# A change to a kernel

A Trainium2 kernel in raw Bass. Each change is traced through the code before it is run; then its result is given, and at the end why.

## The inputs

From the reference program:

~~~python
kernel_name = 'mk_xattn_ffn_d1_seqx_r8_f024b9'
~~~

The reference program's inputs, by name, type and shape:

~~~text
x: float32 [8, 256, 256]
ctx_512: float32 [8, 64, 64]
L0_xattn_Wq: float32 [256, 256]
L0_xattn_Wkv_expand: float32 [512, 64]
L0_xattn_Wout: float32 [256, 256]
L0_ffn_w1: float32 [1024, 256]
L0_ffn_g1: float32 [256]
L0_ffn_w2: float32 [1024, 256]
L0_ffn_g2: float32 [256]
L0_ffn_w3: float32 [256, 1024]
L0_ffn_g3: float32 [1024]
~~~

## The kernel

This version passes the check below. Parts that the changes do not touch are left out, as marked.

~~~python
import concourse.bass as bass
from concourse import mybir
from contextlib import ExitStack
fp32 = mybir.dt.float32
bf16 = mybir.dt.bfloat16
i16 = mybir.dt.int16
fp16 = mybir.dt.float16
ALU = mybir.AluOpType
ACT = mybir.ActivationFunctionType
AX = mybir.AxisListType
P = 128
ROUND = 1.5 * 2.0 ** 23
HALF_STEP = 2.0 ** -24
MASKED = -1.0e35
CLIP = 1e-4
def need(engine, semaphore, value):
    if value > 0:
        engine.wait_ge(semaphore, value)
def build_program(nc, x_d, xT_d, ctxT_d, wqT_d, wkvT_d, woutT_d, w1T_d, g1_d, w2T_d, g2_d, w3T_d, g3_d, out_d):
    B, S, D = x_d.shape
    L = ctxT_d.shape[0]
    SK = ctxT_d.shape[1] // (2 * B)
    H = w1T_d.shape[1]
    NH = 16
    HD = D // NH
    TB = S // P
    DC = D // P
    HC = H // P
    HPC = NH // DC
    PR = HPC // 2
    BD = TB * D
    NT = B * TB
    WN = H * D // P
    stack = ExitStack()
    with stack:
        def sb(name, shape, dt=fp32):
            return stack.enter_context(nc.sbuf_tensor(name, shape, dt))
        def bank(name, columns=512):
            return stack.enter_context(nc.psum_tensor(name, [P, columns], fp32))
        def sem(name):
            return stack.enter_context(nc.semaphore(name))
# ... lines 42 to 46 left out
        wkvT = sb("wkvT", [L, 2 * D])
        ctxT = sb("ctxT", [L, B, 2, SK])
        w_in = sb("w_in", [P, 3 * WN])
# ... lines 50 to 54 left out
        ones = sb("ones", [P, P])
# ... lines 56 to 63 left out
        kT = sb("kT", [P, DC, B * SK])
        v_all = sb("v_all", [P, B, D])
        k_diag = sb("k_diag", [P, 2, DC, PR, SK])
        v_pair = sb("v_pair", [P, 2, 2 * PR, 2, HD])
        neg_half = sb("neg_half", [P, TB])
        ln_bn = sb("ln_bn", [P, B, TB, 6])
        ln_mv = sb("ln_mv", [P, B, TB, 2])
        ln_ve = sb("ln_ve", [P, B, TB])
        ln_rstd = sb("ln_rstd", [P, B, TB])
# ... lines 73 to 75 left out
        probs = sb("probs", [P, TB, NH * SK])
        half_sum = sb("half_sum", [P, TB, NH, SK // 2])
        row_sum = sb("row_sum", [P, TB, NH])
        recip = sb("recip", [P, TB, NH])
# ... lines 80 to 83 left out
        abs_sum = sb("abs_sum", [P, 3])
        w_s = sb("w_s", [P, 3])
        w_tmp = sb("w_tmp", [P, 8, 3])
        w_inv = sb("w_inv", [P, 3])
# ... lines 88 to 94 stand in the diff
        fb_ve = sb("fb_ve", [P, B, TB])
        fb_a = sb("fb_a", [P, B, TB])
        fb_127a = sb("fb_127a", [P, B, TB])
        u = sb("u", [P, 2, TB, 2, D])
        u_max = sb("u_max", [P, B, TB, 2])
        um_x = sb("um_x", [P, B, TB, 2])
        m_x = sb("m_x", [P, B, TB, 2])
        rm_x = sb("rm_x", [P, B, TB, 2])
        qs_x = sb("qs_x", [P, B, TB, 2])
        dq_x = sb("dq_x", [P, B, TB, 2])
        root_x = sb("root_x", [P, B, TB, 2])
        bound_x = sb("bound_x", [P, B, TB, 2])
        q_x = sb("q_x", [P, TB, 2, D], fp16)
        xqT = sb("xqT", [P, NT, 2 * DC, P], fp16)
        gate = w_in[:, 0:2 * H].rearrange("p (t h) -> p t h", t=2)
        c_h = w_in[:, 2 * H:4 * H].rearrange("p (t h) -> p t h", t=2)
# ... lines 111 to 124 left out
        wide = bank("wide", 2048)
        bank4, bank5, bank6, bank7 = bank("bank4"), bank("bank5"), bank("bank6"), bank("bank7")
        halves = (bank6, bank7)
        down_banks = (bank4, bank7)
        GROUPS = ((0, 1), (1, 2), (2, 4), (4, 8))
        x_in = [sem(f"x_in{i}") for i in range(len(GROUPS))]
# ... lines 131 to 143 stand in the diff
        scores_done, max_ready, shifted, probs_ready, half_ready, sums_ready, recip_ready, recip_wide = map(sem, (
            "scores_done", "max_ready", "shifted", "probs_ready", "half_ready", "sums_ready", "recip_ready",
            "recip_wide"))
        sel_sum, sel_ready, rest_ready, parts_ready, maxT_done, maxT_ready = map(sem, (
            "sel_sum", "sel_ready", "rest_ready", "parts_ready", "maxT_done", "maxT_ready"))
        pT_done, pT_ready, pv_done, rT_done, rT_ready, attnT_ready, wo_done, res_done = map(sem, (
# ... lines 150 to 156 stand in the diff
            "um_scaled", "mx_ready", "rmx_ready", "qsx_ready", "dqx_ready", "rootx_ready", "boundx_ready"))
        qx_ready = sem("qx_ready")
        xqT_landed = (sem("xqT_landed_even"), sem("xqT_landed_odd"))
        up1_done, up2_done, gate_ready, hh_ready, sq_ready, c_ready, last_c_ready, cm_ready = map(sem, (
            "up1_done", "up2_done", "gate_ready", "hh_ready", "sq_ready", "c_ready", "last_c_ready", "cm_ready"))
        bound_ready, ms_ready, r_ready, rmh_ready, qsh_ready, dqh_ready = map(sem, (
            "bound_ready", "ms_ready", "r_ready", "rmh_ready", "qsh_ready", "dqh_ready"))
        qh_ready, down_done, y_ready = map(sem, ("qh_ready", "down_done", "y_ready"))
        hT_landed = (sem("hT_landed_even"), sem("hT_landed_odd"))
        stored = (sem("stored_even"), sem("stored_odd"))
        def top_half(ap):
            return ap.bitcast(bf16).rearrange("p (n two) -> p n two", two=2)[:, :, 1]
        def live(b):
            return 0 <= b < B
# ... lines 171 to 176 left out
        with nc.Block() as block:
            @block.sync
            def _(sp):
                def load_x(i):
                    first, end = GROUPS[i]
                    sp.dma_start(x_sb[:, first * BD:end * BD].rearrange("p (n d) -> p n d", d=D),
                                 x_d[first:end].rearrange("b (t p) d -> p (b t) d", p=P)).then_inc(x_in[i], 16)
                def load_xT(i):
                    first, end = GROUPS[i]
                    sp.dma_start(xT[:, :, first * S:end * S],
                                 xT_d[:, first * S:end * S].rearrange("(c p) n -> p c n", p=P)).then_inc(xT_in[i], 16)
                def load_w(i, w):
# ... lines 189 to 196 stand in the diff
                sp.dma_start(woutT[:], woutT_d.rearrange("(c p) o -> p c o", p=P)).then_inc(wout_ld, 16)
                load_xT(2)
                load_x(2)
                load_w(1, w2T_d)
                load_w(2, w3T_d)
                sp.dma_start(g12[:, 0, :], g1_d.partition_broadcast(P)).then_inc(g12_ld, 16)
                sp.dma_start(g12[:, 1, :], g2_d.partition_broadcast(P)).then_inc(g12_ld, 16)
                load_xT(3)
                load_x(3)
                sp.dma_start(g3b[:], g3_d.partition_broadcast(P)).then_inc(g3_ld, 16)
                def tokens_T(b):
                    need(sp, qx_ready, 2 * b + 2)
                    sp.dma_start_transpose(xqT[:, b * TB:(b + 1) * TB, :, :].rearrange("p t n k -> p (t n) k"),
                                           q_x[:].rearrange("p t w d -> p (t w d)")).then_inc(xqT_landed[b % 2], 16)
                def hidden_T(T, t):
                    sp.wait_ge(qh_ready, T + 1)
                    need(sp, down_done, T - 1)
                    sp.dma_start_transpose(hT[:, t, :, :], q_h[:, t, :]).then_inc(hT_landed[t], 16)
                def store(T, t):
                    sp.wait_ge(y_ready, T + 1)
# ... lines 217 to 229 left out
                for t in range(TB):
                    sp.wait_ge(stored[t], 16 * B)
            @block.gpsimd
            def _(pool):
                g = nc.gpsimd
                g.memset(ones[:], 1.0).then_inc(warm_set, 1)
# ... lines 236 to 254 left out
                g.tensor_tensor(out=head_in[:], in0=head_of[:, 0:PR], in1=head_of[:, PR:HPC],
                                op=ALU.add).then_inc(sel_in_set, 1)
                g.affine_select(out=ident_h[:], in_=ident_h[:], compare_op=ALU.is_equal, fill=0.0, base=0,
                                pattern=[[-1, P]], channel_multiplier=1).then_inc(mask_set, 1)
                g.affine_select(out=ident_s[:], in_=ident_s[:], compare_op=ALU.is_equal, fill=0.0, base=-SK,
                                pattern=[[-1, P]], channel_multiplier=1).then_inc(mask_set, 1)
                g.affine_select(out=mask_h[:], in_=mask_h[:], compare_op=ALU.is_ge, fill=MASKED, base=0,
                                pattern=[[0, HPC], [-1, SK]], channel_multiplier=1).then_inc(mask_set, 1)
                g.affine_select(out=mask_s[:], in_=mask_s[:], compare_op=ALU.is_ge, fill=MASKED, base=-SK,
                                pattern=[[0, HPC], [-1, SK]], channel_multiplier=1).then_inc(mask_set, 1)
                g.affine_select(out=key_half[:, 0:1], in_=key_half[:, 0:1], compare_op=ALU.is_ge, fill=0.0,
                                base=SK - 1, pattern=[[0, 1]], channel_multiplier=-1)
                g.affine_select(out=key_half[:, 1:2], in_=key_half[:, 1:2], compare_op=ALU.is_ge, fill=0.0,
                                base=-SK, pattern=[[0, 1]], channel_multiplier=1).then_inc(small_set, 1)
                def keys(b):
                    need(pool, scores_done, 2 * (b - 1))
                    n = 1 if b == 0 else DC
                    g.tensor_tensor(
                        out=k_diag[:, b % 2, 0:n, :, :],
                        in0=kT[:, 0:n, b * SK:(b + 1) * SK].unsqueeze(2).to_broadcast([P, n, PR, SK]),
# ... lines 275 to 291 stand in the diff
                        need(pool, probs_ready, 2 * b + t + 1)
                        e = probs[:, t, :].rearrange("p (n h k) -> p n h k", h=2, k=SK // 2)
                        last = g.tensor_tensor(out=half_sum[:, t, :, :], in0=e[:, :, 0, :], in1=e[:, :, 1, :],
                                               op=ALU.add)
                    last.then_inc(half_ready, 1)
                def factor(b):
                    need(pool, b_stats, b + 1)
                    g.tensor_scalar(fb_ve[:, b, :], fb_mv[:, b, :, 1], 1.0 + 1e-8, 1e-13, ALU.mult,
                                    ALU.add).then_inc(b_ve, 1)
                    need(pool, b_ve, b + 1)
                    g.tensor_tensor(out=fb_a[:, b, :], in0=fb_ve[:, b, :], in1=neg_half[:], op=ALU.pow).then_inc(b_a, 1)
                    need(pool, b_a, b + 1)
                    g.tensor_scalar(fb_127a[:, b, :], fb_a[:, b, :], 127 * HALF_STEP, None, ALU.mult).then_inc(b_127a, 1)
                def token_scales(b):
                    need(pool, u_max_ready, b + 1)
                    g.tensor_tensor(out=um_x[:, b, :, :], in0=u_max[:, b, :, :],
                                    in1=fb_a[:, b, :].unsqueeze(2).to_broadcast([P, TB, 2]),
                                    op=ALU.mult).then_inc(um_scaled, 1)
                    need(pool, um_scaled, b + 1)
                    g.tensor_scalar(m_x[:, b, :, :], um_x[:, b, :, :], CLIP, None, ALU.max).then_inc(mx_ready, 1)
                def token_quant_scales(b):
                    need(pool, b_127a, b + 1)
                    need(pool, rmx_ready, b + 1)
                    g.tensor_tensor(out=qs_x[:, b, :, :], in0=rm_x[:, b, :, :],
                                    in1=fb_127a[:, b, :].unsqueeze(2).to_broadcast([P, TB, 2]),
                                    op=ALU.mult).then_inc(qsx_ready, 1)
                def product_scales(b, n):
                    need(pool, mx_ready, b + n)
                    some = slice(b, b + n)
                    g.tensor_tensor(out=dq_x[:, some, :, :].rearrange("p b t w -> p (b t) w"),
                                    in0=m_x[:, some, :, :].rearrange("p b t w -> p (b t) w"),
                                    in1=w_ath[:, 0:2].unsqueeze(1).to_broadcast([P, n * TB, 2]),
# ... lines 324 to 327 left out
                                    None, ALU.mult).then_inc(rootx_ready, n)
                    g.tensor_tensor(out=bound_x[:, some, :, :].rearrange("p b t k -> p (b t) k"),
                                    in0=dq_x[:, some, :, 1:2].rearrange("p b t w -> p (b t) w").to_broadcast(
# ... lines 331 to 368 stand in the diff
                    iteration(j)
                product_scales(4, 2)
                def gained(T, t):
# ... lines 372 to 374 left out
                def scales(T, t, b):
                    now = slice(t, t + 1)
                    need(pool, sq_ready, T + 1)
                    g.tensor_scalar(ms_h[:, now], sum_sq[:, now], 1e-8, None, ALU.add).then_inc(ms_ready, 1)
                    need(pool, ms_ready, T + 1)
                    g.tensor_tensor(out=r_h[:, now], in0=ms_h[:, now], in1=neg_half[:, 0:1],
                                    op=ALU.pow).then_inc(r_ready, 1)
# ... lines 382 to 384 left out
                    g.tensor_tensor(out=bound_h[:, t, :], in0=r_h[:, now].to_broadcast([P, 2]), in1=bound_x[:, b, t, :],
                                    op=ALU.mult).then_inc(bound_ready, 1)
                pool.wait_ge(g3_ld, 16)
# ... lines 388 to 406 left out
            def _(pe):
                def transpose(out, in_, n=P):
                    return nc.tensor.matmul(out, in_, ident[0:n, 0:n], is_transpose=True, start=True, stop=True)
                def keep_warm(n):
                    for _ in range(n):
                        nc.tensor.matmul(wide[:, 512:512 + P], ones[:], ones[:], start=True, stop=True)
                def values_of(b):
                    for n in range(2):
# ... lines 415 to 420 stand in the diff
                        need(pe, qT_ready, b)
                    for kc in range(DC):
                        last = nc.tensor.matmul(bank5[:, oc * S:(oc + 1) * S], wqT[:, kc, oc * P:(oc + 1) * P],
                                                xT[:, kc, b * S:(b + 1) * S], start=(kc == 0), stop=(kc == DC - 1))
                    last.then_inc(q_done, 1)
                def scores(b):
                    need(pe, probs_ready, 2 * b)
                    for h, (to_token, mask) in enumerate(((ident_h, mask_h), (ident_s, mask_s))):
                        rows = slice(h * SK, (h + 1) * SK)
                        nc.tensor.matmul(wide[:, h * 512:(h + 1) * 512], to_token[rows, :], mask[rows, :, :],
# ... lines 431 to 435 left out
                    for t in range(TB):
                        for c in range(DC):
                            for h in range(2):
                                rows = slice(h * SK, (h + 1) * SK)
                                n = (t * 2 + h) * 512 + c * PR * SK
                                last = nc.tensor.matmul(wide[:, n:n + PR * SK], qT[rows, c, t * P:(t + 1) * P],
                                                        k_diag[rows, b % 2, c, :, :], start=(t == 1 and c == 0),
                                                        stop=True, skip_group_check=True)
                        last.then_inc(scores_done, 1)
                def maxima_T(b):
                    need(pe, parts_ready, b + 1)
                    need(pe, qT_ready, b + 1)
                    parts = max_part[:].rearrange("p i q n -> p (i q n)")
                    nc.tensor.matmul((bank5 if b else bank6)[:].bitcast(bf16)[:, 0:P], top_half(parts), ident_h[:],
                                     is_transpose=True, start=True, stop=True).then_inc(maxT_done, 1)
                def subtract_maxima(b):
                    need(pe, maxT_ready, b + 1)
                    for i in range(4):
                        rows = slice(32 * i, 32 * i + 32)
                        last = nc.tensor.matmul(wide[:, i * 512:(i + 1) * 512], maxT[rows, :], neg_sel[rows, :, :],
                                                start=False, stop=True, skip_group_check=True)
                    last.then_inc(shifted, 1)
                def recip_T(b):
                    need(pe, recip_wide, b + 1)
                    need(pe, res_done, b)
                    for c in range(DC):
                        for t in range(TB):
                            last = transpose(bank4[:, c * S + t * P:c * S + (t + 1) * P], recip_w[:, t, c * P:(c + 1) * P])
                    last.then_inc(rT_done, 1)
                def probs_T(b, t):
                    need(pe, probs_ready, 2 * b + t + 1)
                    for c in range(2):
                        need(pe, pT_ready, 4 * b + 2 * t + c - 1)
                        for i in range(PR):
                            n = c * PR + i
                            last = transpose(halves[c][:, i * P:(i + 1) * P], probs[:, t, n * P:(n + 1) * P])
                        last.then_inc(pT_done, 1)
                def weigh(b):
# ... lines 474 to 476 left out
                    for c in range(DC):
                        for r in range(PR):
                            last = nc.tensor.matmul(bank4[32 * r:32 * r + 32, c * S:(c + 1) * S],
                                                    v_pair[:, b % 2, c * PR + r, :, :], probsT[:, c * PR + r, :],
                                                    start=True, stop=True)
                    last.then_inc(pv_done, 1)
                def project(b):
                    need(pe, attnT_ready, b + 1)
                    for t in range(TB):
                        for c in range(DC):
                            last = nc.tensor.matmul(bank4[:, t * D:(t + 1) * D], attnT[:, c, t * P:(t + 1) * P],
                                                    woutT[:, c, :], start=(c == 0), stop=(c == DC - 1))
                    last.then_inc(wo_done, 1)
# ... lines 490 to 492 left out
                pe.wait_ge(wq_ld, 16)
                for kc in range(DC):
                    last = nc.tensor.matmul(wide[:, 0:D], mean_w[:], wq_in[:, kc, :], start=(kc == 0),
                                            stop=(kc == DC - 1))
                last.then_inc(mean_done, 1)
                keep_warm(4)
# ... lines 499 to 531 stand in the diff
                    maxima_T(j + 1)
                    recip_T(j)
                    subtract_maxima(j + 1)
                    if live(j + 2):
                        query(j + 2, 0)
# ... lines 537 to 548 stand in the diff
                    if w == 0:
                        need(pe, xqT_landed[T // TB % 2], 16 * (T // TB // 2 + 1))
                        need(pe, gate_ready, T)
                    else:
                        need(pe, hh_ready, T)
                    for n in range(H // 512):
                        for c in range(DC):
                            cols = w * WN + c * H + n * 512
                            last = nc.tensor.matmul(wide[:, (w * 2 + n) * 512:(w * 2 + n + 1) * 512],
                                                    xqT[:, T, w * DC + c, :], wT[:, cols:cols + 512],
                                                    start=(c == 0), stop=(c == DC - 1))
                    last.then_inc((up1_done, up2_done)[w], 1)
                def down(T, t):
                    need(pe, hT_landed[t], 16 * (T // TB + 1))
                    if T == 0:
                        need(pe, res_done, B)
                    need(pe, y_ready, T - 1)
                    w_cols = wT[:, 2 * WN:3 * WN].rearrange("p (n o) -> p n o", o=D)
                    for n in range(HC):
# ... lines 568 to 574 stand in the diff
                probs_T(7, 0)
                probs_T(7, 1)
                recip_T(7)
# ... lines 578 to 590 left out
            def _(act):
                a = nc.scalar
                def query_copy(b):
# ... lines 594 to 603 stand in the diff
                        a.copy(probsT[:, c * PR:(c + 1) * PR, t * P:(t + 1) * P],
                               halves[c][:].rearrange("p (n s) -> p n s", s=P)).then_inc(pT_ready, 1)
                def recip_widen(b):
                    need(act, recip_ready, b + 1)
                    need(act, rT_done, b)
                    a.copy(recip_w[:].rearrange("p t (n d) -> p (t n) d", d=HD),
                           recip[:].rearrange("p t n -> p (t n)").unsqueeze(2).to_broadcast(
                               [P, TB * NH, HD])).then_inc(recip_wide, 1)
                def recip_T_copy(b):
                    need(act, rT_done, b + 1)
                    a.copy(recipT[:].rearrange("p c s -> p (c s)"), bank4[:]).then_inc(rT_ready, 1)
                def exponentials(b):
                    need(act, shifted, b + 1)
                    need(act, rstd_done, b + 1)
                    need(act, half_ready, b)
                    for t in range(TB):
                        need(act, pT_done, 4 * b - 2 + 2 * t)
                        a.activation(probs[:, t, :], wide[:, t * 1024:(t + 1) * 1024], ACT.Exp,
                                     scale=ln_rstd[:, b, t:t + 1]).then_inc(probs_ready, 1)
                def abs_sums(i):
                    act.wait_ge(w_ld[i], 16)
                    a.activation(wT[:, i * WN:(i + 1) * WN], w_in[:, i * WN:(i + 1) * WN], ACT.Abs,
# ... lines 626 to 633 stand in the diff
                    if b:
                        act.wait_ge(xqT_landed[(b - 1) % 2], 16 * ((b - 1) // 2 + 1))
                    for t in range(TB):
                        for w in range(2):
                            last = a.activation(q_x[:, t, w, :], u[:, b % 2, t, w, :], ACT.Identity,
                                                scale=qs_x[:, b, t, w:w + 1])
                        last.then_inc(qx_ready, 1)
# ... lines 641 to 669 stand in the diff
                for j in range(B - 1):
                    iteration(j)
                def silu(T, t, b):
                    need(act, up1_done, T + 1)
                    need(act, dqx_ready, b + 1)
                    if T == 0:
                        act.wait_ge(tanh_ready, 3)
                    need(act, hh_ready, T - 1)
                    a.activation(gate[:, t, :], wide[:, 0:H], ACT.Silu,
# ... lines 679 to 710 left out
            def _(dve):
                v = nc.vector
                def measure(b):
                    dve.wait_ge(x_in[group(b)], 16)
                    for t in range(TB):
                        v.bn_stats(ln_bn[:, b, t, :], x_tile(b, t)).then_inc(bn_done, 1)
                def aggregate(b):
                    need(dve, bn_done, 2 * b + 2)
                    for t in range(TB):
                        last = v.bn_aggr(ln_mv[:, b, t, :], ln_bn[:, b, t, :])
                    last.then_inc(stats_done, 1)
                def by_head(ap, t):
                    return ap[:].rearrange("p (t n k) -> p t n k", t=TB, k=SK)[:, t, :, :]
# ... lines 724 to 726 left out
                def maximum(b, t):
                    need(dve, scores_done, 2 * b + t + 1)
                    need(dve, maxT_done, b)
                    v.tensor_reduce(out=max_part[:, 2 * t:2 * t + 2, 0, :],
                                    in_=by_head(wide, t).rearrange("p (g n) k -> p g n k", g=2), op=ALU.max,
                                    axis=AX.X).then_inc(max_ready, 1)
                def split_maxima(b):
                    need(dve, max_ready, 2 * b + 2)
                    v.tensor_tensor(max_part[:, :, 1, :], max_part[:, :, 0, :], top_halves(0),
                                    ALU.subtract).then_inc(rest_ready, 1)
                    need(dve, rest_ready, b + 1)
                    v.tensor_tensor(max_part[:, :, 2, :], max_part[:, :, 1, :], top_halves(1),
                                    ALU.subtract).then_inc(parts_ready, 1)
                def maxima_T_copy(b):
# ... lines 741 to 748 stand in the diff
                    v.reciprocal(recip[:], row_sum[:]).then_inc(recip_ready, 1)
                def divide(b):
                    need(dve, pv_done, b + 1)
                    need(dve, rT_ready, b + 1)
                    v.tensor_tensor(attnT[:].rearrange("p c s -> p (c s)"), bank4[:],
                                    recipT[:].rearrange("p c s -> p (c s)"), ALU.mult).then_inc(attnT_ready, 1)
                def residual(b):
                    need(dve, wo_done, b + 1)
                    cols = slice(b * BD, (b + 1) * BD)
                    v.tensor_tensor(x_sb[:, cols], bank4[:], x_sb[:, cols], ALU.add).then_inc(res_done, 1)
# ... lines 759 to 762 left out
                def aggregate_sum(b):
                    need(dve, b_bn, 2 * b + 2)
                    for t in range(TB):
                        last = v.bn_aggr(fb_mv[:, b, t, :], fb_bn[:, b, t, :])
                    last.then_inc(b_stats, 1)
                def centre_gain(b):
                    need(dve, b_stats, b + 1)
                    need(dve, qx_ready, 2 * (b - 1))
                    for t in range(TB):
                        last = v.scalar_tensor_tensor(
                            out=u[:, b % 2, t, :, :], in0=x_tile(b, t).unsqueeze(1).to_broadcast([P, 2, D]),
                            scalar=fb_mv[:, b, t, 0:1], in1=g12[:], op0=ALU.subtract, op1=ALU.mult)
                    last.then_inc(u_ready, 1)
                def token_max(b):
                    need(dve, u_ready, b + 1)
                    v.tensor_reduce(out=u_max[:, b, :, :], in_=u[:, b % 2, :, :, :], op=ALU.max, axis=AX.X,
                                    apply_absolute_value=True).then_inc(u_max_ready, 1)
# ... lines 780 to 789 stand in the diff
                    instruction.then_inc(ws_step, 1)
                    dve.wait_ge(ws_step, steps[0])
                sq, poly, one_minus, log, diff, small = (w_tmp[:, n, :] for n in range(6))
                def weight_means():
                    dve.wait_ge(wsum_done, 1)
                    step(v.tensor_scalar(w_s[:], bank7[:, 0:3], 1.0 / (H * D), None, ALU.mult))
                    step(v.tensor_scalar(w_inv[:], w_s[:], 1e-8, None, ALU.add))
                    v.reciprocal(w_inv[:], w_inv[:]).then_inc(inv_ready, 1)
                def series():
                    step(v.tensor_tensor(sq, w_s[:], w_s[:], ALU.mult))
                    step(v.tensor_scalar(poly, sq, 1.0 / 13, None, ALU.mult))
                    for n in (11, 9, 7, 5, 3):
                        step(v.scalar_tensor_tensor(out=poly, in0=poly, scalar=1.0 / n, in1=sq, op0=ALU.add,
                                                    op1=ALU.mult))
                    step(v.scalar_tensor_tensor(out=poly, in0=poly, scalar=1.0, in1=w_s[:], op0=ALU.add, op1=ALU.mult))
                def log_input():
                    step(v.tensor_scalar(one_minus, w_s[:], -1.0, 1.0, ALU.mult, ALU.add))
                    step(v.reciprocal(one_minus, one_minus))
# ... lines 808 to 810 left out
                def log_branch():
                    dve.wait_ge(ln_out, 1)
                    step(v.tensor_scalar(log, w_ln[:], 0.5, None, ALU.mult))
                    step(v.tensor_tensor(diff, poly, log, ALU.subtract))
                    step(v.tensor_tensor(diff, diff, small, ALU.mult))
                    step(v.tensor_tensor(w_ath[:], log, diff, ALU.add))
                    v.tensor_scalar(w_ath[:], w_ath[:], 1.0 / 127 / HALF_STEP, None, ALU.mult).then_inc(ath_ready, 1)
                    dve.wait_ge(ath_ready, 1)
                    v.tensor_scalar(w_down[:, 1:2], w_ath[:, 2:3], 1.0, None, ALU.mult).then_inc(w_down_ready, 1)
                    v.tensor_scalar(w_down[:, 2:3], w_ath[:, 2:3], CLIP, None, ALU.mult).then_inc(w_down_ready, 1)
                dve.wait_ge(ident_set, 1)
                v.tensor_reduce(
                    out=row_sel[:], in_=ident[:].rearrange("p (i q n) -> p n i q", i=4, q=4)[:, :, :, 0:3],
                    op=ALU.add, axis=AX.XY).then_inc(sel_sum, 1)
                dve.wait_ge(mean_done, 1)
                v.scalar_tensor_tensor(
                    out=wqT[:], in0=wq_in[:], scalar=float(HD) ** -0.5,
# ... lines 828 to 864 stand in the diff
                    if j >= 1:
                        if j == 1:
                            dve.wait_ge(g12_ld, 32)
                        measure_sum(j - 1)
                        aggregate_sum(j - 1)
# ... lines 870 to 890 stand in the diff
                    need(dve, gate_ready, T + 1)
                    need(dve, up2_done, T + 1)
                    v.tensor_tensor(hh[:, t, :], gate[:, t, :], wide[:, H:2 * H], ALU.mult).then_inc(hh_ready, 1)
# ... lines 894 to 897 left out
                def hidden_max(T, t):
# ... lines 899 to 902 left out
                    v.tensor_reduce(out=c_max[:, t:t + 1], in_=c_h[:, t, :], op=ALU.max, axis=AX.X,
                                    apply_absolute_value=True).then_inc(cm_ready, 1)
                def hidden_scale(T, t):
                    one = slice(t, t + 1)
                    need(dve, cm_ready, T + 1)
                    v.reciprocal(rm_h[:, one], c_max[:, one]).then_inc(rmh_ready, 1)
# ... lines 909 to 914 left out
                def finish(T, t, b):
# ... lines 916 to 918 left out
                    v.scalar_tensor_tensor(out=y[:, t, :], in0=down_banks[t][:, 0:D], scalar=dq_h[:, T % 4:T % 4 + 1],
                                           in1=x_sb[:, T * D:(T + 1) * D], op0=ALU.mult,
                                           op1=ALU.add).then_inc(y_ready, 1)
# ... lines 922 to 956 left out
def laid_out(inputs):
    import numpy as np
    arrays = {name: np.asarray(inputs[name]) for name in _INS}
    D = arrays["x"].shape[-1]
    hd = D // 16
    rows = np.arange(D).reshape(2, 2, 4, hd).transpose(1, 0, 2, 3).reshape(D)
    wkv, ctx = arrays["L0_xattn_Wkv_expand"], arrays["ctx_512"]
# ... lines 964 to 988 left out
~~~

## The check

Each version is built for the chip and then run in the instruction-level simulator with its race detector on. The run must end, and the outputs must be finite and agree with the reference within bounds. A version can fail by a data race, a semaphore race, a deadlock, NaN or inf, wrong values, a read of memory that it has not written, or a refusal by the build. The simulator fills memory that was never written with NaN and refuses most reads of bytes that still belong to an earlier tile.

## Change 1, to the kernel above

~~~diff
--- before.py
+++ after.py
@@ -88,7 +88,7 @@
         w_ln = sb("w_ln", [P, 3])
         w_ath = sb("w_ath", [P, 3])
         w_down = sb("w_down", [P, 3])
-        w_tanh = sb("w_tanh", [P, WN])
+        w_int = sb("w_int", [P, 2, WN], i16)
         wT = sb("wT", [P, 3 * WN], bf16)
         fb_bn = sb("fb_bn", [P, B, TB, 6])
         fb_mv = sb("fb_mv", [P, B, TB, 2])
@@ -131,13 +131,13 @@
         xT_in = [sem(f"xT_in{i}") for i in range(len(GROUPS))]
         def group(b):
             return next(i for i, (first, end) in enumerate(GROUPS) if first <= b < end)
-        wq_ld, ctx_ld, wkv_ld, wout_ld, g12_ld, g3_ld = map(sem, (
-            "wq_ld", "ctx_ld", "wkv_ld", "wout_ld", "g12_ld", "g3_ld"))
+        wq_ld, ctx_ld, rest_ld, wkv_ld, wout_ld, g12_ld, g3_ld = map(sem, (
+            "wq_ld", "ctx_ld", "rest_ld", "wkv_ld", "wout_ld", "g12_ld", "g3_ld"))
         w_ld = [sem(f"w{i}_ld") for i in (1, 2, 3)]
         ones_set, warm_set, mean_set, ident_set, mask_set, sel_in_set, small_set, const_set = map(sem, (
             "ones_set", "warm_set", "mean_set", "ident_set", "mask_set", "sel_in_set", "small_set", "const_set"))
-        mean_done, wqT_set, kT_done, kT0_set, kT1_set, v_done, v_early, v_late = map(sem, (
-            "mean_done", "wqT_set", "kT_done", "kT0_set", "kT1_set", "v_done", "v_early", "v_late"))
+        mean_done, wqT_set, kT_done, kT0_set, kT1_set, kT2_set, kT3_set, v_done, v_ready = map(sem, (
+            "mean_done", "wqT_set", "kT_done", "kT0_set", "kT1_set", "kT2_set", "kT3_set", "v_done", "v_ready"))
         bn_done, stats_done, ve_done, rstd_done = map(sem, ("bn_done", "stats_done", "ve_done", "rstd_done"))
         q_done, qT_ready, kp_ready, kp0_ready, vp_ready = map(sem, (
             "q_done", "qT_ready", "kp_ready", "kp0_ready", "vp_ready"))
@@ -150,7 +150,8 @@
             "pT_done", "pT_ready", "pv_done", "rT_done", "rT_ready", "attnT_ready", "wo_done", "res_done"))
         abs_done, wsum_done, ws_step, inv_ready, ln_in, ln_out, ath_ready, w_down_ready = map(sem, (
             "abs_done", "wsum_done", "ws_step", "inv_ready", "ln_in", "ln_out", "ath_ready", "w_down_ready"))
-        tanh_ready, tern_ready = map(sem, ("tanh_ready", "tern_ready"))
+        tanh_ready = sem("tanh_ready")
+        tern_ld = [sem(f"tern{i}_ld") for i in (1, 2, 3)]
         b_bn, b_stats, b_ve, b_a, b_127a, u_ready, u_max_ready = map(sem, (
             "b_bn", "b_stats", "b_ve", "b_a", "b_127a", "u_ready", "u_max_ready"))
         um_scaled, mx_ready, rmx_ready, qsx_ready, dqx_ready, rootx_ready, boundx_ready = map(sem, (
@@ -189,8 +190,11 @@
                     sp.dma_start(w_in[:, i * WN:(i + 1) * WN].rearrange("p (c h) -> p c h", h=w.shape[1]),
                                  w.rearrange("(c p) h -> p c h", p=P)).then_inc(w_ld[i], 16)
                 sp.dma_start(wkvT[:], wkvT_d).then_inc(wkv_ld, 16)
-                sp.dma_start(ctxT[:].rearrange("l b n k -> l (b n k)"), ctxT_d).then_inc(ctx_ld, 16)
+                early = 4 * SK
+                ctx = ctxT[:].rearrange("l b n k -> l (b n k)")
+                sp.dma_start(ctx[:, 0:early], ctxT_d[:, 0:early]).then_inc(ctx_ld, 16)
                 load_x(0)
+                sp.dma_start(ctx[:, early:], ctxT_d[:, early:]).then_inc(rest_ld, 16)
                 load_xT(1)
                 load_x(1)
                 load_w(0, w1T_d)
@@ -275,17 +279,19 @@
                         in1=head_in[:].unsqueeze(1).unsqueeze(3).to_broadcast([P, n, PR, SK]),
                         op=ALU.mult).then_inc(kp_ready, 1)
                 def values(b):
+                    need(pool, v_ready, b // 2 + 1)
                     need(pool, pv_done, b - 1)
                     g.tensor_tensor(
                         out=v_pair[:, b % 2, :, :, :], in0=v_all[:, b, :].rearrange("p (n h d) -> p n h d", h=2, d=HD),
                         in1=key_half[:].unsqueeze(1).unsqueeze(3).to_broadcast([P, 2 * PR, 2, HD]),
                         op=ALU.mult).then_inc(vp_ready, 1)
-                def norm(b):
-                    need(pool, stats_done, b + 1)
-                    g.tensor_scalar(ln_ve[:, b, :], ln_mv[:, b, :, 1], 1e-5, None, ALU.add).then_inc(ve_done, 1)
-                    need(pool, ve_done, b + 1)
-                    g.tensor_tensor(out=ln_rstd[:, b, :], in0=ln_ve[:, b, :], in1=neg_half[:],
-                                    op=ALU.pow).then_inc(rstd_done, 1)
+                def norm(b, n):
+                    need(pool, stats_done, b + n)
+                    g.tensor_scalar(ln_ve[:, b:b + n, :], ln_mv[:, b:b + n, :, 1], 1e-5, None, ALU.add).then_inc(ve_done, n)
+                    need(pool, ve_done, b + n)
+                    g.tensor_tensor(out=ln_rstd[:, b:b + n, :], in0=ln_ve[:, b:b + n, :],
+                                    in1=neg_half[:].unsqueeze(1).to_broadcast([P, n, TB]),
+                                    op=ALU.pow).then_inc(rstd_done, n)
                 def half_sums(b):
                     need(pool, sums_ready, b)
                     for t in range(TB):
@@ -331,38 +337,41 @@
                                         [P, n * TB, 2]),
                                     in1=w_down[:, 0:2].unsqueeze(1).to_broadcast([P, n * TB, 2]),
                                     op=ALU.mult).then_inc(boundx_ready, n)
+                def ternary(i):
+                    need(pool, tanh_ready, i + 1)
+                    pool.dma_start(wT[:, i * WN:(i + 1) * WN], w_int[:, i % 2, :]).then_inc(tern_ld[i], 16)
                 pool.wait_ge(sel_in_set, 1)
                 pool.wait_ge(kT0_set, 1)
                 keys(0)
-                norm(0)
+                norm(0, 1)
                 pool.wait_ge(small_set, 2)
                 pool.wait_ge(kT1_set, 1)
                 keys(1)
-                pool.wait_ge(v_early, 1)
+                g.memset(w_down[:, 0:1], 127 / CLIP * HALF_STEP).then_inc(const_set, 1)
+                norm(1, 1)
                 values(0)
-                values(1)
-                g.memset(w_down[:, 0:1], 127 / CLIP * HALF_STEP).then_inc(const_set, 1)
-                norm(1)
-                half_sums(0)
                 def iteration(j):
                     if j >= 2:
                         token_quant_scales(j - 2)
+                    if j == 0:
+                        pool.wait_ge(kT2_set, 1)
+                        pool.wait_ge(kT3_set, 1)
                     if live(j + 2):
                         keys(j + 2)
+                    values(j + 1)
                     if j >= 1:
-                        if j == 1:
-                            pool.wait_ge(v_early, 2)
-                        if j == 3:
-                            pool.wait_ge(v_late, 2)
-                        values(j + 1)
                         factor(j - 1)
+                    if 2 <= j < 5:
+                        ternary(j - 2)
                     if j == B - 2:
                         pool.wait_ge(w_down_ready, 2)
                         pool.wait_ge(const_set, 1)
                         product_scales(0, 4)
                     half_sums(j + 1)
-                    if live(j + 2):
-                        norm(j + 2)
+                    if j == 0:
+                        norm(2, 2)
+                    if j == 1:
+                        norm(4, 4)
                     if j >= 1:
                         token_scales(j - 1)
                 for j in range(B - 1):
@@ -415,6 +424,9 @@
                         last = nc.tensor.matmul((bank4 if b % 4 == 0 else bank7)[:, n * D:(n + 1) * D],
                                                 ctxT[:, b + n, :, :], wkvT[:, D:2 * D], start=True, stop=True)
                     last.then_inc(v_done, 1)
+                def keys_rest(c, bank_):
+                    nc.tensor.matmul(bank_[:, 0:(B - 2) * SK], wkvT[:, c * P:(c + 1) * P],
+                                     ctxT[:, 2:B, 0, :], start=True, stop=True).then_inc(kT_done, 1)
                 def query(b, oc):
                     if oc == 0:
                         pe.wait_ge(xT_in[group(b)], 16)
@@ -499,33 +511,37 @@
                 pe.wait_ge(wkv_ld, 16)
                 pe.wait_ge(ctx_ld, 16)
                 for c in range(DC):
-                    last = nc.tensor.matmul(wide[:, (2 + c) * 512:(3 + c) * 512], wkvT[:, c * P:(c + 1) * P],
-                                            ctxT[:, :, 0, :], start=True, stop=True)
-                    last.then_inc(kT_done, 1)
+                    nc.tensor.matmul(wide[:, (2 + c) * 512:(2 + c) * 512 + 2 * SK], wkvT[:, c * P:(c + 1) * P],
+                                     ctxT[:, 0:2, 0, :], start=True, stop=True).then_inc(kT_done, 1)
                 pe.wait_ge(wqT_set, 1)
                 for oc in range(DC):
                     query(0, oc)
-                values_of(0)
+                pe.wait_ge(rest_ld, 16)
+                keys_rest(0, bank6)
                 pe.wait_ge(mask_set, 4)
                 pe.wait_ge(kT0_set, 1)
                 pe.wait_ge(kT1_set, 1)
                 scores(0)
+                query(1, 0)
+                query(1, 1)
+                keys_rest(1, bank7)
+                pe.wait_ge(sel_ready, 1)
+                pe.wait_ge(kT2_set, 1)
+                maxima_T(0)
+                values_of(0)
+                subtract_maxima(0)
+                pe.wait_ge(kT3_set, 1)
                 values_of(2)
-                query(1, 0)
-                pe.wait_ge(sel_ready, 1)
-                maxima_T(0)
-                pe.wait_ge(v_early, 1)
+                pe.wait_ge(v_ready, 1)
                 values_of(4)
-                subtract_maxima(0)
-                query(1, 1)
-                pe.wait_ge(v_early, 2)
+                pe.wait_ge(v_ready, 2)
                 values_of(6)
                 pe.wait_ge(ident_set, 1)
                 def iteration(j):
                     scores(j + 1)
                     if j == 0:
-                        pe.wait_ge(v_late, 2)
-                    if j == 2:
+                        pe.wait_ge(v_ready, 4)
+                    if j == 1:
                         pe.wait_ge(inv_ready, 1)
                     probs_T(j, 0)
                     probs_T(j, 1)
@@ -537,12 +553,12 @@
                     weigh(j)
                     if live(j + 2):
                         query(j + 2, 1)
-                    if j == 1:
-                        pe.wait_ge(abs_done, 3)
-                        nc.tensor.matmul(bank7[:, 0:3], ones[:], abs_sum[:], start=True, stop=True).then_inc(wsum_done, 1)
                     if j == 0:
                         pe.wait_ge(wout_ld, 16)
                     project(j)
+                    if j == 0:
+                        pe.wait_ge(abs_done, 3)
+                        nc.tensor.matmul(bank7[:, 0:3], ones[:], abs_sum[:], start=True, stop=True).then_inc(wsum_done, 1)
                 for j in range(B - 1):
                     iteration(j)
                 def up(T, w):
@@ -568,7 +584,8 @@
                         last = nc.tensor.matmul(down_banks[t][:, 0:D], hT[:, t, n, :], w_cols[:, n, :],
                                                 start=(n == 0), stop=(n == HC - 1))
                     last.then_inc(down_done, 1)
-                pe.wait_ge(tern_ready, 3)
+                for i in range(3):
+                    pe.wait_ge(tern_ld[i], 16)
                 need(pe, probs_ready, 2 * B)
                 up(0, 0)
                 up(0, 1)
@@ -594,10 +611,6 @@
                     need(act, q_done, DC * (b + 1))
                     need(act, scores_done, 2 * b)
                     a.copy(qT[:].rearrange("p c s -> p (c s)"), bank5[:]).then_inc(qT_ready, 1)
-                def values_copy(b):
-                    act.wait_ge(v_done, b // 2 + 1)
-                    a.copy(v_all[:, b:b + 2, :].rearrange("p b d -> p (b d)"),
-                           (bank4 if b % 4 == 0 else bank7)[:]).then_inc(v_late, 1)
                 def probs_T_copy(b, t):
                     for c in range(2):
                         need(act, pT_done, 4 * b + 2 * t + c + 1)
@@ -626,8 +639,9 @@
                                  accum_out=abs_sum[:, i:i + 1]).then_inc(abs_done, 1)
                 def weight_tanh(i):
                     act.wait_ge(inv_ready, 1)
-                    need(act, tern_ready, i)
-                    a.activation(w_tanh[:], w_in[:, i * WN:(i + 1) * WN], ACT.Tanh,
+                    if i == 2:
+                        act.wait_ge(tern_ld[0], 16)
+                    a.activation(w_int[:, i % 2, :], w_in[:, i * WN:(i + 1) * WN], ACT.Tanh,
                                  scale=w_inv[:, i:i + 1]).then_inc(tanh_ready, 1)
                 def quantise(b):
                     need(act, qsx_ready, b + 1)
@@ -641,29 +655,29 @@
                 act.dma_start(wq_in[:], wqT_d.rearrange("(c p) o -> p c o", p=P)).then_inc(wq_ld, 16)
                 act.dma_start(xT[:, :, 0:S], xT_d[:, 0:S].rearrange("(c p) n -> p c n", p=P)).then_inc(xT_in[0], 16)
                 act.wait_ge(kT_done, 2)
-                a.copy(kT[:, 1, :], wide[:, 1536:2048]).then_inc(kT1_set, 1)
+                a.copy(kT[:, 1, 0:2 * SK], wide[:, 1536:1536 + 2 * SK]).then_inc(kT1_set, 1)
                 query_copy(0)
+                query_copy(1)
+                act.wait_ge(kT_done, 4)
+                a.copy(kT[:, 1, 2 * SK:B * SK], bank7[:, 0:(B - 2) * SK]).then_inc(kT3_set, 1)
+                exponentials(0)
                 abs_sums(0)
-                query_copy(1)
-                values_copy(4)
-                exponentials(0)
-                values_copy(6)
                 abs_sums(1)
                 def iteration(j):
                     recip_widen(j)
-                    if j >= 2:
-                        quantise(j - 2)
                     probs_T_copy(j, 0)
                     probs_T_copy(j, 1)
                     recip_T_copy(j)
                     exponentials(j + 1)
                     if live(j + 2):
                         query_copy(j + 2)
+                    if j >= 2:
+                        quantise(j - 2)
                     if j == 0:
                         abs_sums(2)
-                    if 2 <= j < 5:
-                        weight_tanh(j - 2)
-                    if j == 5:
+                    if 1 <= j < 4:
+                        weight_tanh(j - 1)
+                    if j == 4:
                         act.wait_ge(ln_in, 1)
                         a.activation(w_ln[:], w_ln[:], ACT.Ln).then_inc(ln_out, 1)
                         a.activation(warm_exp[:], ln_rstd[:, 0, 0:1], ACT.Exp)
@@ -741,8 +755,17 @@
                     need(dve, maxT_done, b + 1)
                     need(dve, shifted, b)
                     v.tensor_copy(maxT[:].bitcast(fp32), (bank5 if b else bank6)[:, 0:P // 2]).then_inc(maxT_ready, 1)
+                def first_sums():
+                    for t in range(TB):
+                        need(dve, probs_ready, t + 1)
+                        last = v.tensor_reduce(out=row_sum[:, t, :],
+                                               in_=probs[:, t, :].rearrange("p (n k) -> p n k", k=SK), op=ALU.add,
+                                               axis=AX.X)
+                    last.then_inc(sums_ready, 1)
+                    dve.wait_ge(sums_ready, 1)
+                    v.reciprocal(recip[:], row_sum[:]).then_inc(recip_ready, 1)
                 def sums(b):
-                    need(dve, half_ready, b + 1)
+                    need(dve, half_ready, b)
                     v.tensor_reduce(out=row_sum[:], in_=half_sum[:], op=ALU.add, axis=AX.X).then_inc(sums_ready, 1)
                     need(dve, sums_ready, b + 1)
                     need(dve, recip_wide, b)
@@ -780,10 +803,6 @@
                 def token_recip(b):
                     need(dve, mx_ready, b + 1)
                     v.reciprocal(rm_x[:, b, :, :], m_x[:, b, :, :]).then_inc(rmx_ready, 1)
-                def ternary(i):
-                    need(dve, tanh_ready, i + 1)
-                    v.tensor_scalar(wT[:, i * WN:(i + 1) * WN], w_tanh[:], ROUND, ROUND, ALU.add,
-                                    ALU.subtract).then_inc(tern_ready, 1)
                 steps = [0]
                 def step(instruction):
                     steps[0] += 1
@@ -828,37 +847,41 @@
                     in1=wide[:, 0:D].unsqueeze(1).to_broadcast([P, DC, D]), op0=ALU.mult,
                     op1=ALU.subtract).then_inc(wqT_set, 1)
                 dve.wait_ge(kT_done, 1)
-                v.tensor_copy(kT[:, 0, :], wide[:, 1024:1536]).then_inc(kT0_set, 1)
-                measure(0)
-                aggregate(0)
+                v.tensor_copy(kT[:, 0, 0:2 * SK], wide[:, 1024:1024 + 2 * SK]).then_inc(kT0_set, 1)
                 dve.wait_ge(sel_in_set, 1)
                 dve.wait_ge(kT1_set, 1)
                 v.tensor_tensor(k_diag[:, 0, 1, :, :], kT[:, 1, 0:SK].unsqueeze(1).to_broadcast([P, PR, SK]),
                                 head_in[:].unsqueeze(2).to_broadcast([P, PR, SK]), ALU.mult).then_inc(kp0_ready, 1)
+                measure(0)
+                aggregate(0)
+                dve.wait_ge(kT_done, 3)
+                v.tensor_copy(kT[:, 0, 2 * SK:B * SK], bank6[:, 0:(B - 2) * SK]).then_inc(kT2_set, 1)
                 dve.wait_ge(sel_sum, 1)
                 v.tensor_scalar(neg_sel[:], row_sel[:].unsqueeze(2).to_broadcast([P, HPC, SK]), -1.0, None,
                                 ALU.mult).then_inc(sel_ready, 1)
                 def values_copy(b):
                     dve.wait_ge(v_done, b // 2 + 1)
                     v.tensor_copy(v_all[:, b:b + 2, :].rearrange("p b d -> p (b d)"),
-                                  (bank4 if b % 4 == 0 else bank7)[:]).then_inc(v_early, 1)
-                values_copy(0)
+                                  (bank4 if b % 4 == 0 else bank7)[:]).then_inc(v_ready, 1)
                 dve.wait_ge(small_set, 1)
                 maximum(0, 0)
                 maximum(0, 1)
                 split_maxima(0)
-                values_copy(2)
                 maxima_T_copy(0)
+                values_copy(0)
                 measure(1)
                 aggregate(1)
-                sums(0)
+                values_copy(2)
+                first_sums()
+                values_copy(4)
+                values_copy(6)
                 def iteration(j):
+                    if j == 1:
+                        weight_means()
                     if j >= 2:
                         token_recip(j - 2)
                     if j >= 1:
                         residual(j - 1)
-                    if j == 6:
-                        log_branch()
                     maximum(j + 1, 0)
                     maximum(j + 1, 1)
                     split_maxima(j + 1)
@@ -870,21 +893,23 @@
                     maxima_T_copy(j + 1)
                     if j >= 1:
                         centre_gain(j - 1)
-                    if live(j + 2):
-                        measure(j + 2)
-                        aggregate(j + 2)
+                        token_max(j - 1)
+                    if j == 0:
+                        for b in range(2, 4):
+                            measure(b)
+                            aggregate(b)
                     divide(j)
-                    if 3 <= j < 6:
-                        ternary(j - 3)
-                    if j >= 1:
-                        token_max(j - 1)
-                    sums(j + 1)
-                    if j == 1:
-                        weight_means()
+                    if j == 0:
+                        for b in range(4, B):
+                            measure(b)
+                            aggregate(b)
                     if j == 2:
                         series()
                     if j == 3:
                         log_input()
+                    if j == 5:
+                        log_branch()
+                    sums(j + 1)
                 for j in range(B - 1):
                     iteration(j)
                 def gated(T, t):
~~~

### Trace

1. Inventory of the diff, in order.
- `w_tanh` [P, WN] fp32 becomes `w_int` [P, 2, WN] i16.
- Semaphores: `rest_ld`, `kT2_set`, `kT3_set`, `v_ready`, `tern_ld[3]` added; `v_early`, `v_late`, `tern_ready` removed.
- SP: the ctxT load is split at column 4*SK.
- Pool: `values` waits on `v_ready`; `norm` takes n; `ternary` becomes a casting DMA; `half_sums(0)` is gone; the prologue and iteration are reordered.
- PE: kT comes in pieces (wide, bank6, bank7); values_of, query and wsum matmul are moved.
- ACT: `values_copy` removed, kT copy split, quantise moved, tanh one iteration earlier into i16.
- DVE: `first_sums` added; `sums(b)` waits `half_ready, b`; `ternary` removed; the measures are batched; weight_means and log_branch moved.

2. Shapes. `rows = slice(h * SK, (h + 1) * SK)` on two halves gives SK=64; `kT[:, 1, :]` equals 512 columns, so B=8. D=256 follows from bank4 holding t*D for two t, and H=1024 from `wide[:, H:2 * H]`. WN=2048. `w_tanh` was 8192 bytes and `w_int` is 2*2048*2 = 8192 bytes, so space does not grow.

3. Split context load. Columns 0 to 255 of ctx are b=0,1 with both halves. The first key matmuls read `ctxT[:, 0:2, 0, :]` after `ctx_ld` 16. `keys_rest` reads `ctxT[:, 2:B, 0, :]` after `pe.wait_ge(rest_ld, 16)`. `values_of(0)` reads b=0,1 and values_of(2) onward reads later ones, after the same wait. Each byte has landed.

4. kT banks. Does anything overwrite bank6 or bank7 before its copy? keys_rest(0) fills 384 columns of bank6; maxima_T(0) writes bank6 after `pe.wait_ge(kT2_set, 1)`. keys_rest(1) fills bank7; values_of(2) writes bank7 after `pe.wait_ge(kT3_set, 1)`. scores(0) overwrites wide banks 2 and 3 after kT0_set and kT1_set. All three are separated by semaphores. On the reading side, Pool keys(2) onward follow kT2_set and kT3_set in iteration 0; keys(1) needs only columns 64 to 127, held by the first copies.

5. values. values_copy(0) drains bank4 (v_ready 1) before values_of(4); values_copy(2) drains bank7 (v_ready 2) before values_of(6). PE iteration 0 waits v_ready 4 before probs_T writes bank7. Pool values(b) waits b//2+1: b=0 → 1, b=3 → 2, b=7 → 4, matching the copies. One DVE queue makes all increments, in order.

6. Can the prologue advance? PE scores(0) leads to DVE maximum(0, 0/1), split_maxima(0), PE maxima_T(0), DVE maxima_T_copy(0), PE subtract_maxima(0). ACT: query_copy(0), query_copy(1) (scores_done 2, q_done 4), kT3 copy after kT_done 4, exponentials(0) with shifted 1, rstd_done 1 from norm(0, 1), and `need(act, half_ready, 0)`, which is no wait. probs_ready reaches 2. DVE first_sums then runs, giving sums_ready 1 and recip_ready 1, followed by values_copy(4) and (6). The prologue completes.

7. The count of `half_ready` has changed, so each waiter needs a check. Its printed producer is `last.then_inc(half_ready, 1)` in Pool `half_sums(b)`. Before, half_sums(0) ran in the prologue and half_sums(b) produced value b+1. Now the first call is half_sums(1) in Pool iteration 0, producing value 1. first_sums increments sums_ready and recip_ready only. Waiters:
- DVE sums(b): `need(dve, half_ready, b)`, b=1 → 1, adjusted to the new count.
- ACT exponentials(b): `need(act, half_ready, b)`. No hunk touches this function. The hunk headers agree: after the one at 594→611 that drops four lines, the offset is 13, and the next one at 626→639 is also 13, so nothing between them changed.

8. Following exponentials(1) by hand. ACT iteration 0: recip_widen(0) (recip_ready 1), two probs_T_copy, recip_T_copy(0), then exponentials(1). Its waits before the loop are shifted 2, rstd_done 2 and half_ready 1. PE can supply shifted 2: scores(1) needs probs_ready 2, and subtract_maxima(1) needs maxT_ready 2, both reachable. rstd_done 2 comes from Pool norm(1, 1). half_ready 1 needs half_sums(1), whose first wait is `need(pool, probs_ready, 2 * b + t + 1)` = 3. probs_ready stands at 2; value 3 is produced only by the first activation inside exponentials(1). ACT waits for Pool and Pool waits for ACT.

9. Could another increment break the circle? Pool's calls are all in the diff: prologue keys, norm, values, then iteration 0 with keys(2), values(1), half_sums(1). Earlier calls do not touch half_ready. Some lines are left out, and nothing printed suggests a half_ready increment there. The stall leaves DVE at sums(1), since `need(dve, half_ready, 1)` also fails, and PE at `pe.wait_ge(abs_done, 3)`, because abs_sums(2) follows exponentials(1) on ACT. Nothing progresses.

10. Remaining places. The cast i16 → bf16 DMA is issued from Pool, which the Trainium skill's DMA page requires for a cast. `w_int` slot 0 is reused by weight_tanh(2) after `tern_ld[0]` 16; PE waits each tern_ld at 16 on its own semaphore. The wsum matmul writes bank7 in j=0, DVE reads it in weight_means at j=1, and PE holds probs_T(1, 0) with inv_ready at j=1. Batched norm(2, 2) waits stats_done 4 and norm(4, 4) waits 8, both produced in DVE iteration 0. These later places would be in order but are mostly not reached.

11. Weighing. No race or unwritten read appears before the stall; kT, bank6, bank7 and v_all are all guarded. The circle between `need(act, half_ready, b)` at b=1 and `probs_ready` 3 in half_sums(1) exists on every schedule. The forecast is a hang in the first iteration, with ACT, Pool, DVE and PE all blocked.

Verdict before the run: it deadlocks (chance of passing: 3 in 100).

### Result

The version deadlocked.

~~~text
DeadlockException: Deadlock detected!
simulate(): machine quiescent with 16 timeline(s) still parked — deadlock:
  Core 0: ACT waits for PL, PL waits for ACT.
  Core 0: ACT is stuck at I-1577 (EventSemaphore, just before kernel.py:634): half_ready (Sem148) is 0 and must be >= 1. PL I-222 (TensorTensor, kernel.py:300) would add 1, but comes 1 instruction after I-220, where PL is stuck; 6 more instructions would add to it.
  Core 0: PL is stuck at I-220 (TensorTensor, kernel.py:300): probs_ready (Sem147) is 2 and must be >= 3. ACT I-1578 (Activation, kernel.py:634) would add 1, but comes 1 instruction after I-1577, where ACT is stuck; 13 more instructions would add to it.
  Core 0: SP is stuck at I-70 (DmaTransposeAnt, kernel.py:213): qx_ready (Sem192) is 0 and must be >= 2. ACT I-1636 (Activation, kernel.py:652) would add 1, but comes 34 instructions after I-1577, where ACT is stuck; 15 more 
~~~

## Trying a fix

Step 8 found this circle: ACT waits for `half_ready` 1 (it is 0), PL for `probs_ready` 3 (it is 2). A repair must lower the count by one in `exponentials`, since `half_sums(b - 1)` now brings `half_ready` to `b - 1`; `recip_ready` already covers `first_sums`.

~~~diff
--- before.py
+++ after.py
@@ -629,5 +629,5 @@
                     need(act, shifted, b + 1)
                     need(act, rstd_done, b + 1)
-                    need(act, half_ready, b)
+                    need(act, half_ready, b - 1)
                     for t in range(TB):
                         need(act, pT_done, 4 * b - 2 + 2 * t)
~~~

`exponentials(1)` no longer waits for `half_sums(1)`, and `recip_widen(0)` already places it after the reads of `first_sums`. For b of 2 and more, count b - 1 means `half_sums(b - 1)` has read `probs`; the next increment needs exponentials of b first, so no semaphore race arises. What remains is what the hang hid: rounding of tanh into `w_int`, the casting DMA, bank7 around the moved weight sum, and left-out waits. The printed counts for these agree. Chance of passing: 88 in 100.

The patched version passed the check.

The pass confirms that lowering the count in `exponentials` frees the first iteration, and that the batched norms, the casting DMA and the moved weight sum pass the check behind it; it was not run on a chip. The patch cures the fault and takes back no part of the change. Lowering the count is not the only repair: restoring `half_sums(0)` in the prologue would also supply the count. `sums(b)` would then have to wait for b + 1 again, since its wait for b would be met before `half_sums(b)` had run, and part of the change would be taken back.

## Why change 1 failed

A wait needs an increment that is not itself behind that wait. The rule is read from the code and the message; the Trainium skill's page "Debugging Trainium Hangs" names unsatisfiable semaphore waits as a cause of hangs. Before the change `half_sums(0)` ran in the prologue and supplied the first count, so the wait in `exponentials(1)` was met early. A chip would hang too (not run).

The trace in hindsight. Steps 7 and 8 decided it: they recounted `half_ready` and followed `exponentials(1)` to `half_sums(1)`. Step 7 rested on diff offsets for a waiter that stands in no hunk; the message and the patch, whose search line matched, confirm that line. Step 9 left unseen lines open; the message settles that nothing there supplied the increment in time. Step 8 has one false detail: the first wait of `half_sums(1)` is `need(pool, sums_ready, b)`, met by `first_sums`, and the `probs_ready` wait comes after it; the cycle is unchanged. The PE stall at `abs_done` and the DVE stall at `sums(1)` are not in the printed part of the message, but follow from the code. The later places in step 10 were mostly not reached in the failing run; the patched version ran through them and passed.

To carry over. When a change removes an increment of a counting semaphore, recount every waiter on every engine, including functions the diff leaves alone, and check which reader each shifted wait used to protect.
